# A change to a kernel

A Trainium2 kernel in raw Bass. Each change is traced through the code before it is run; then its result is given, and at the end why.

## The inputs

From the reference program:

~~~python
kernel_name = 'mk_decoder_preln_d2_seqx_r4_0ae1ba'
~~~

The reference program's inputs, by name, type and shape:

~~~text
x: float32 [2, 1024, 256]
ctx_1024: float32 [2, 77, 256]
mask_BxS2_bf0: bool [2, 77]
L0_attn_norm_w: float32 [256]
L0_attn_W_in: float32 [1024, 256]
L0_attn_conv_w: float32 [512, 1, 4]
L0_attn_conv_b: float32 [512]
L0_attn_W_x: float32 [192, 512]
L0_attn_W_dt: float32 [512, 64]
L0_attn_b_dt: float32 [512]
L0_attn_A_log: float32 [512, 64]
L0_attn_Dp: float32 [512]
L0_attn_W_out: float32 [256, 512]
L0_xattn_W_q: float32 [256, 256]
L0_xattn_W_k: float32 [256, 256]
L0_xattn_W_v: float32 [256, 256]
L0_xattn_W_o: float32 [256, 256]
L0_ffn_ln1_w: float32 [256]
L0_ffn_ln1_b: float32 [256]
L0_ffn_ln2_w: float32 [256]
L0_ffn_ln2_b: float32 [256]
L0_ffn_conv_w: float32 [256, 1, 3]
L0_ffn_attn_w: float32 [256, 768]
L0_ffn_proj_w: float32 [256, 256]
L0_ffn_router_w: float32 [256, 4]
L0_ffn_expert_wv: float32 [4, 256, 2048]
L0_ffn_expert_proj: float32 [4, 1024, 256]
L1_attn_w_qkv: float32 [768, 256]
L1_attn_w_proj: float32 [256, 256]
L1_attn_b_proj: float32 [256]
L1_xattn_W: float32 [256, 256]
L1_xattn_b: float32 [256]
L1_ffn_W1: float32 [1024, 256]
L1_ffn_b1: float32 [1024]
L1_ffn_W2: float32 [256, 1024]
L1_ffn_b2: float32 [256]
~~~

## The kernel

This version passes the check below. Parts that the changes do not touch are left out, as marked.

~~~python
from contextlib import ExitStack
import concourse.bass as bass
from concourse import mybir
F32 = mybir.dt.float32
BF16 = mybir.dt.bfloat16
I32 = mybir.dt.int32
ALU = mybir.AluOpType
ACT = mybir.ActivationFunctionType
AX = mybir.AxisListType
P = 128
B, T, D = 2, 1024, 256
N = B * T
C = D // P
W = 512
NCH = N // W
CPB = T // W
DI, DS, DC, DR = 512, 64, 4, 64
CI = DI // P
H, DK = 16, 16
S2 = 77
E_, FF = 4, 1024
TAPS = 3
EPS = 1e-5
EPS_F32 = 1.1920929e-07
NEG = -1e30
# ... lines 26 to 30 left out
    def __init__(self, sem):
        self.sem, self.base = sem, 0
    def at(self, k):
        return self.base + k
    def passed(self, k):
        self.base += k
class Core:
    def __init__(self, nc, ctx):
        self.nc, self.ctx, self.signals, self.names = nc, ctx, {}, 0
    def sb(self, name, shape, dt=F32, ctx=None):
        self.names += 1
        return (ctx or self.ctx).enter_context(self.nc.sbuf_tensor(f"{name}_{self.names}", shape, dt))
    def sig(self, name):
        if name not in self.signals:
            self.signals[name] = Signal(self.ctx.enter_context(self.nc.semaphore(name)))
        return self.signals[name]
# ... lines 47 to 58 left out
def norm(k, src, dst, centre=True, eps=EPS, weight=None, bias=None, loads=(), later=(), later_in=None, fills=()):
    nc, ps = k.nc, k.ps
# ... lines 61 to 65 left out
    with ExitStack() as ctx:
# ... lines 67 to 72 left out
        VAR = NCH
# ... lines 74 to 76 left out
        if loads:
            moved = k.sig("moved")
            @block.sync
            def _(sp):
                for to, source in loads:
                    sp.dma_start(to, source).then_inc(moved.sem, 16)
                for to, source in later:
                    sp.dma_start(to, source).then_inc(later_in.sem, 16)
                sp.wait_ge(moved.sem, moved.at(16 * len(loads)))
        @block.tensor
        def _(pe):
            if centre:
                for c in range(NCH):
# ... lines 90 to 92 left out
                    mm.then_inc(mean_ready.sem, 1)
            for c in range(NCH):
                pe.wait_ge(squared.sem, squared.at(c + 1))
                for b in range(C):
                    mm = pe.matmul(ps[:, VAR + c, :], k.inv[:, :], sq[:, c, b, :], start=(b == 0), stop=(b == C - 1))
                mm.then_inc(var_ready.sem, 1)
        @block.vector
        def _(dve):
# ... lines 101 to 105 left out
            for c in range(NCH):
                dve.wait_ge(var_ready.sem, var_ready.at(c + 1))
                dve.wait_ge(root_squared.sem, root_squared.at(c + 1))
                dve.scalar_tensor_tensor(rstd[:, c, :], ps[:, VAR + c, :], float(eps), r0sq[:, c, :],
                                         ALU.add, ALU.mult).then_inc(newton.sem, 1)
                dve.wait_ge(newton.sem, newton.at(c + 1))
                dve.tensor_scalar(rstd[:, c, :], rstd[:, c, :], -0.5, 1.5, ALU.mult, ALU.add).then_inc(corrected.sem, 1)
# ... lines 113 to 119 left out
        def _(act):
            def affine_chunk(c):
# ... lines 122 to 125 left out
                for b in range(C):
                    x = dst[:, b, c * W:(c + 1) * W]
                    act.activation(x, x, ACT.Identity, scale=weight[:, b:b + 1],
                                   bias=bias[:, b:b + 1] if bias is not None else 0.0).then_inc(normed.sem, 1)
# ... lines 130 to 133 left out
            for c in range(NCH):
                act.wait_ge(var_ready.sem, var_ready.at(c + 1))
                act.activation(r0[:, c, :], ps[:, VAR + c, :], ACT.Abs_reciprocal_sqrt,
                               bias=k.eps[:, 0:1] if eps == EPS else k.eps[:, 1:2]).then_inc(root_ready.sem, 1)
# ... lines 138 to 143 left out
        def _(pool):
            for n, (to, value) in enumerate(fills):
                pool.memset(to, value).then_inc(filled.sem, 1)
# ... lines 147 to 164 left out
    if loads:
        moved.passed(16 * len(loads))
    filled.passed(len(fills))
class Tile:
    def __init__(self, products, engine, take, rows=P, cols=W, then=None):
# ... lines 170 to 177 stand in the diff
    if pending:
        tiles = tiles + pending.tiles
    summed = k.sig("summed")
    taken = {"act": k.sig("taken_act"), "dve": k.sig("taken_dve")}
    followed, went_by = k.sig("followed"), k.sig("went_by")
    done = {"act": 0, "dve": 0}
    count = []
    for t in tiles:
        done[t.engine] += 1
        count.append(done[t.engine])
    with nc.Block() as block:
        @block.tensor
        def _(pe):
            for n, t in enumerate(tiles):
# ... lines 192 to 199 stand in the diff
                mm.then_inc(summed.sem, 1)
        def take_all(eng, name):
            for n, t in enumerate(tiles):
                if pending and name == "dve" and n == min(own, banks):
                    pending.normalise(eng)
                if t.engine == name:
                    eng.wait_ge(summed.sem, summed.at(n + 1))
                    t.take(eng, ps[0:t.rows, n % banks, 0:t.cols]).then_inc(taken[name].sem, 1)
# ... lines 208 to 214 left out
        def _(dve):
            for n, step in enumerate(beside):
# ... lines 217 to 220 left out
        if pending:
            @block.sync
            def _(sp):
                pending.fetch(sp)
    summed.passed(len(tiles))
    went_by.passed(len(beside))
    followed.passed(sum(1 for t in tiles if t.then))
    for name in taken:
# ... lines 229 to 236 stand in the diff
    return lambda eng, bank: eng.tensor_copy(dst, bank)
def steps(k, name, ops):
    chain = k.sig(name)
    with k.nc.Block() as block:
        def run(eng, mine):
            for n, (who, call) in enumerate(ops):
                if who == mine:
                    if n:
                        eng.wait_ge(chain.sem, chain.at(n))
                    call(eng).then_inc(chain.sem, 1)
            eng.wait_ge(chain.sem, chain.at(len(ops)))
        @block.vector
        def _(dve):
            run(dve, "dve")
        @block.scalar
        def _(act):
            run(act, "act")
        @block.gpsimd
        def _(pool):
            run(pool, "pool")
    chain.passed(len(ops))
# ... lines 258 to 272 left out
def mamba(k, a):
    X = k.X
    with ExitStack() as ctx:
        XN = k.sb("XN", [P, C, N], ctx=ctx)
# ... lines 277 to 281 left out
        A = k.sb("A", [P, CI, DS], ctx=ctx)
        rms_w = k.sb("rms_w", [P, C], ctx=ctx)
        norm(k, X, XN, loads=[(w_in[:], a["w_in"]), (w_x[:], a["w_x"]), (w_dt[:], a["w_dt"]), (w_out[:], a["w_out"]),
                              (vec[:], a["mamba_vec"]), (A[:], a["a_log"]), (rms_w[:], a["rms_w"])])
        add_into(k, X, XN)
        norm(k, XN, XN, centre=False, eps=EPS_F32, weight=rms_w)
# ... lines 288 to 291 left out
def mamba_batch(k, b, XN, w_in, w_x, w_dt, w_out, vec, A, diag, ctx):
    X = k.X
# ... lines 294 to 302 left out
    tiles = []
    for h in range(CPB):
        for m in range(C):
            prods = [(w_out[:, c, m * P:(m + 1) * P], du[:, c, h * W:(h + 1) * W]) for c in range(CI)]
# ... lines 307 to 309 left out
def scan_inputs(k, b, XN, w_in, w_x, w_dt, vec, A, diag, zs, u, delta, du, c_hm, c_lo, ctx):
    nc, ps = k.nc, k.ps
# ... lines 312 to 318 left out
    PAIRS, ROOM = len(LOG1P_PAIRS), 3
# ... lines 320 to 339 left out
        cols, part = slice(h * W, (h + 1) * W), slice(0, DVE_PART)
        x, e, p = delta[:, part, cols], e_[:, h, part, :], poly[:, part, :]
        n = h * SOFT_DVE
        for f, (_, b) in enumerate(LOG1P_PAIRS):
# ... lines 344 to 356 left out
        cols, part = slice(h * W, (h + 1) * W), slice(DVE_PART, CI)
# ... lines 358 to 367 left out
        for f, (_, b) in enumerate(LOG1P_PAIRS):
# ... lines 369 to 474 left out
                dve.wait_ge(summed.sem, summed.at(index["C", h, 0] + 1))
# ... lines 476 to 532 left out
def scan(k, b, A, delta, du, u, c_hm, c_lo, diag, zs, ctx):
    nc, ps = k.nc, k.ps
    UN = 4
# ... lines 536 to 549 left out
    ACC, DEC, CB = 0, 4, 7
# ... lines 551 to 572 left out
    with nc.Block() as block:
# ... lines 574 to 696 left out
        def _(pe):
# ... lines 698 to 714 left out
            def sum_states(q, i, j, part, weighed, summed):
                pe.wait_ge(weighed.sem, number(q, i, weighed.at(j + 3)))
                for c in part:
                    mm = pe.matmul(ps[:, ACC + c, :], k.ident[:, :], hc[:, j % 2, c, :], start=False, stop=False,
                                   skip_group_check=True)
                mm.then_inc(summed.sem, 1)
# ... lines 721 to 741 left out
    dbu_ready.passed(STATES)
    c_ready.passed(STATES)
    carried.passed(DS + 2)
    for s in (weighed_dve, weighed_pool, summed_dve, summed_pool):
# ... lines 746 to 797 stand in the diff
                    pe.wait_ge(weighed.sem, weighed.at(2 * s - 1))
# ... lines 799 to 806 stand in the diff
                    m = 2 * s + j // 2
                    mm = pe.matmul(ps[:, 2 * (m % 3) + j % 2, first:first + P], k.ident16[:], k.early_query[:],
# ... lines 809 to 821 stand in the diff
            scores(0)
            for s in range(NS):
                if s + 1 < NS:
                    scores(s + 1)
                sums(s)
# ... lines 827 to 833 stand in the diff
                act.activation(prob[0:krows, m % 4, :, first:W],
                               ps[0:krows, 2 * (m % 3):2 * (m % 3) + 2, first:W], ACT.Exp).then_inc(weighed.sem, 1)
        @block.vector
        def _(dve):
            for n in range(NG):
                dve.wait_ge(used.sem, used.at(ends[n]))
# ... lines 840 to 867 stand in the diff
    used.passed(NS)
# ... lines 869 to 930 stand in the diff
                    c, par = divmod(group, 2)
                    at = n * room
                    for j in range(STRIPS):
                        strip = slice(32 * j, 32 * j + 32)
                        mm = pe.matmul(ps[:, STRIPS * (f % 2) + j, at:at + m], qx[strip, par, c, t * P:(t + 1) * P],
                                       kx[strip, par, c, o:o + m], start=True, stop=True)
                        if not masked:
                            mm.then_inc(scored.sem, 1)
                    for j in range(STRIPS if masked else 0):
                        pe.matmul(ps[:, STRIPS * (f % 2) + j, at + m - P:at + m], k.ident16[:], k.late_key[:],
                                  start=False, stop=True, skip_group_check=True).then_inc(scored.sem, 1)
# ... lines 942 to 987 stand in the diff
    X = k.X
    with ExitStack() as ctx:
        XN = k.sb("XN", [P, C, N], ctx=ctx)
# ... lines 991 to 1017 stand in the diff
    with ExitStack() as ctx:
        H2 = k.sb("H2", [P, C, N], ctx=ctx)
        vec = k.sb("ffn_vec", [P, C, 4 + TAPS], ctx=ctx)
        with ExitStack() as c1:
            norm(k, X, H2, loads=[(vec[:], a["ffn_vec"])])
            HN = k.sb("HN", [P, C, N], ctx=c1)
            w = k.sb("w_attn", [P, C, 5 * D], ctx=c1)
            wo = k.sb("w_proj", [P, C, D], ctx=c1)
            rope = k.sb("rope", [P, 2, T], ctx=c1)
# ... lines 1027 to 1033 stand in the diff
                    pending = causal_batch(k, b, HN, H2, vec, w, wo, rope, qs[b], recip, pending, c2)
            project(k, [], pending=pending)
        experts(k, a, H2, vec)
def causal_batch(k, b, HN, H2, vec, w, wo, rope, q, recip, pending, ctx):
    kk = k.sb("kk", [P, C, T], ctx=ctx)
    v = k.sb("v", [P, T // P, D], ctx=ctx)
    with ExitStack() as c2:
        hc = k.sb("hc", [P, C, T], ctx=c2)
        turned = k.sb("turned_qk", [P, 2, C, T], ctx=c2)
        ops = []
        for c in range(C):
            x = HN[:, c, b * T:(b + 1) * T]
            ops.append(("dve", lambda e, c=c, x=x: e.tensor_scalar(hc[:, c, :], x, vec[:, c, 6:7], None, ALU.mult)))
# ... lines 1047 to 1049 left out
        steps(k, "chain", ops)
        tiles = []
        for h in range(CPB):
            cols = slice(h * W, (h + 1) * W)
            for n, (dst, table, into) in enumerate(((q, 0, None), (turned[:, 0], 1, q), (kk, 0, None),
                                                    (turned[:, 1], 1, kk))):
                for m in range(C):
                    prods = [(w[:, c, n * D + m * P:n * D + (m + 1) * P], hc[:, c, cols]) for c in range(C)]
                    x, y = dst[:, m, cols], into[:, m, cols] if into else None
                    tiles.append(Tile(prods, "dve", lambda e, bank, x=x, table=table, cols=cols:
                                      e.tensor_tensor(x, bank, rope[:, table, cols], ALU.mult),
                                      then=(lambda e, x=x, y=y: e.tensor_tensor(y, y, x, ALU.add)) if into else None))
            for t in range(4 * h, 4 * h + 4):
# ... lines 1063 to 1069 stand in the diff
    TT = N // P
    NT = TT + E_ - 1
    with ExitStack() as ctx:
        wv = k.sb("w_wv", [P, E_ * C * 2 * FF], ctx=ctx)
        wp = k.sb("w_down", [P, E_ * FT * D], ctx=ctx)
        HN = k.sb("HN", [P, C, N], ctx=ctx)
        rows = k.sb("rows", [P, TT, D], ctx=ctx)
        wr = k.sb("w_router", [P, C, E_], ctx=ctx)
        before = k.sb("before", [P, P], ctx=ctx)
# ... lines 1079 to 1083 left out
        norm(k, H2, HN, weight=vec[:, :, 2], bias=vec[:, :, 3],
             loads=[(wr[:], a["router"]), (before[:], a["before"]), (counts[:], a["tile_counts"]),
                    (xs, k.zeros[:].rearrange("p (a d) -> p a d", a=1).broadcast_to([P, NT, D]))],
             later=[(wv[:], a["expert_wv"]), (wp[:], a["expert_proj"])], later_in=weights_in)
# ... lines 1088 to 1093 left out
        with nc.Block() as block:
# ... lines 1095 to 1101 left out
            def _(pe):
                for h in range(NCH):
                    pe.wait_ge(gathered[h].sem, gathered[h].at(16 * W // P))
                    for t in range(W // P):
                        for c in range(C):
                            mm = pe.transpose(ps[:, 2 * h + c, t * P:(t + 1) * P],
                                              rows[:, h * (W // P) + t, c * P:(c + 1) * P], k.ident[:])
                    mm.then_inc(turned.sem, 1)
            @block.vector
            def _(dve):
                for h in range(NCH):
                    dve.wait_ge(turned.sem, turned.at(h + 1))
                    x = X[:, :, h * W:(h + 1) * W]
                    dve.tensor_tensor(x, x, ps[:, 2 * h:2 * h + 2, :], ALU.add).then_inc(added.sem, 1)
# ... lines 1116 to 1119 left out
def sort_tokens(k, X, H2, HN, wr, before, counts, rows, slot, expert):
    nc, ps = k.nc, k.ps
    TT = N // P
    NT = TT + E_ - 1
    with ExitStack() as ctx:
# ... lines 1125 to 1142 left out
        with nc.Block() as block:
            @block.tensor
            def _(pe):
# ... lines 1146 to 1149 left out
                mm.then_inc(logits_ready.sem, 1)
                def turn(g):
# ... lines 1152 to 1157 left out
                    mm.then_inc(turned.sem, 1)
# ... lines 1159 to 1165 left out
            def _(act):
                for g in range(TT // 2):
                    act.wait_ge(turned.sem, turned.at(g + 1))
                    act.activation(rows[:, 2 * g:2 * g + 2, :], ps[:, 2 + g % 6, :].rearrange("p (t d) -> p t d", t=2),
                                   ACT.Copy).then_inc(rows_in.sem, 1)
# ... lines 1171 to 1223 left out
    def __init__(self, i, c):
        self.i, self.c = i, c
    def times(self, per, extra=0):
# ... lines 1227 to 1232 left out
def run_tiles(k, wv, wp, rows, slot, expert, weights_in, NT, ctx):
    nc, ps = k.nc, k.ps
    FT = FF // P
# ... lines 1236 to 1247 left out
    pair, gated, hidden = k.sig("pair"), k.sig("gated"), k.sig("hidden")
    hid_turned, hid_copied, down = k.sig("hid_turned"), k.sig("hid_copied"), k.sig("down")
    y_copied = k.sig("y_copied")
    HID, OUT, XT = 4, 6, 7
# ... lines 1252 to 1391 left out
def linear(k, a):
    nc, ps, X = k.nc, k.ps, k.X
    with ExitStack() as ctx:
        XN = k.sb("XN", [P, C, N], ctx=ctx)
        w = k.sb("w_qkv", [P, C, 3 * D], ctx=ctx)
        wo = k.sb("w_lproj", [P, C, D], ctx=ctx)
        bias = k.sb("lbias", [P, C], ctx=ctx)
        same = k.sb("same_head", [P, P], ctx=ctx)
        norm(k, X, XN, loads=[(w[:], a["lin_qkv"]), (wo[:], a["lin_proj"]), (bias[:], a["lin_bias"]),
                              (same[:], a["same_head"])])
# ... lines 1402 to 1405 left out
        tiles = []
# ... lines 1407 to 1421 left out
        steps(k, "chain", [("dve", lambda e: e.memset(ones[:], 1.0))])
        tiles = []
# ... lines 1424 to 1434 left out
        recip = k.sb("recip", [P, 2, W], ctx=ctx)
        summed, root, root_sq = k.sig("lin_summed"), k.sig("lin_root"), k.sig("lin_root_sq")
        newton, attended = k.sig("lin_newton"), k.sig("lin_attended")
        projected, added = k.sig("lin_projected"), k.sig("lin_added")
        SUM, Z, OUT = 0, 2, 4
# ... lines 1440 to 1501 left out
def cross_one(k, a):
    nc, ps, X = k.nc, k.ps, k.X
    G = W // P
    with ExitStack() as ctx:
        XN = k.sb("XN", [P, C, N], ctx=ctx)
        w = k.sb("w_one", [P, C, D], ctx=ctx)
        bias = k.sb("one_bias", [P, C], ctx=ctx)
        cx = k.sb("cx", [P, C, B * S2], ctx=ctx)
# ... lines 1510 to 1512 left out
        steps(k, "chain", [("dve", lambda e: e.memset(ct[:], 0.0))])
        norm(k, X, XN, loads=[(w[:], a["one_w"]), (bias[:], a["one_bias"]), (cx[:], a["ctx"]),
                              (ct[0:S2, :, :], a["ctx_rows"])]
             + [(mask_in[:, b, :], a["mask"][b:b + 1, :].broadcast_to([P, S2])) for b in range(B)])
        yp = k.sb("yp", [P, C, B * S2], ctx=ctx)
        xp = k.sb("xp", [P, C, N], ctx=ctx)
        steps(k, "chain", [("dve", lambda e: e.tensor_copy(mask[:], mask_in[:])),
                           ("dve", lambda e: e.tensor_scalar(mask[:], mask[:], -3e38, 10.0, ALU.mult, ALU.mult))])
        tiles = []
# ... lines 1522 to 1532 left out
        tiles = []
# ... lines 1534 to 1544 left out
        steps(k, "chain", [("dve", lambda e: e.tensor_reduce(tflat, flat, AX.X, ALU.max)),
                           ("dve", lambda e: e.tensor_tensor(flat, flat, tb, ALU.subtract)),
                           ("act", lambda e: e.activation(flat, flat, ACT.Exp)),
                           ("dve", lambda e: e.tensor_reduce(tflat, flat, AX.X, ALU.add)),
                           ("dve", lambda e: e.reciprocal(tflat, tflat)),
                           ("dve", lambda e: e.tensor_tensor(flat, flat, tb, ALU.mult)),
                           ("dve", lambda e: e.memset(pt[:], 0.0))])
        turned, copied = k.sig("turned"), k.sig("pt_copied")
        with nc.Block() as block:
            @block.tensor
            def _(pe):
                for h in range(NCH):
                    for g in range(G):
                        mm = pe.transpose(ps[0:S2, h, g * P:(g + 1) * P], sc[:, h, g, :], k.ident[:])
                    mm.then_inc(turned.sem, 1)
            @block.scalar
            def _(act):
                for h in range(NCH):
                    act.wait_ge(turned.sem, turned.at(h + 1))
                    act.activation(pt[0:S2, h, :], ps[0:S2, h, :], ACT.Copy).then_inc(copied.sem, 1)
        turned.passed(NCH)
        copied.passed(NCH)
        tiles = []
# ... lines 1568 to 1579 left out
def feed_forward(k, a):
    X = k.X
    FT = FF // P
    with ExitStack() as ctx:
        XN = k.sb("XN", [P, C, N], ctx=ctx)
# ... lines 1585 to 1588 left out
        norm(k, X, XN, loads=[(w1[:], a["ff_w1"]), (w2[:], a["ff_w2"]), (b1[:], a["ff_b1"]), (b2[:], a["ff_b2"])])
        s = k.sb("tern_s", [P, 2], ctx=ctx)
        r = k.sb("tern_r", [P, 2], ctx=ctx)
        room = k.sb("tern_room", [P, C * FF], ctx=ctx)
        steps(k, "chain", [("dve", lambda e: e.tensor_reduce(s[:, 0:1], w1[:], AX.X, ALU.add, apply_absolute_value=True)),
                           ("dve", lambda e: e.tensor_reduce(s[:, 1:2], w2[:], AX.X, ALU.add, apply_absolute_value=True))])
        project(k, [Tile([(k.inv[:], s[:])], "dve", lambda e, bank: e.tensor_scalar(
            r[:], bank, D / (D * FF), 1e-8, ALU.mult, ALU.max), cols=2)])
        steps(k, "chain", [("dve", lambda e: e.reciprocal(r[:], r[:]))]
              + [("dve", step) for step in ternary_steps(w1[:], r[:, 0:1], room[:])])
        hid = k.sb("ff_hid", [P, FT, N], ctx=ctx)
        tiles = []
        for h in range(NCH):
            cols = slice(h * W, (h + 1) * W)
            for f in range(FT):
                prods = [(w1[:, c * FF + f * P:c * FF + (f + 1) * P], XN[:, c, cols]) for c in range(C)]
                tiles.append(Tile(prods, "act", lambda e, bank, f=f, cols=cols: e.activation(
                    hid[:, f, cols], bank, ACT.Gelu, bias=b1[:, f:f + 1])))
        project(k, tiles, beside=ternary_steps(w2[:], r[:, 1:2], room[:]))
        tiles = []
        for h in range(NCH):
            cols = slice(h * W, (h + 1) * W)
            for m in range(C):
                prods = [(w2[:, f * D + m * P:f * D + (m + 1) * P], hid[:, f, cols]) for f in range(FT)]
# ... lines 1613 to 1616 left out
def build(nc, a, out, stages=None):
    ctx = ExitStack()
    with ctx:
        k = Core(nc, ctx)
        k.ps = ctx.enter_context(nc.psum_tensor("ps", [P, 8, W], F32))
        k.X = k.sb("X", [P, C, N])
        k.ident = k.sb("ident", [P, P])
# ... lines 1624 to 1626 left out
        k.roots = k.sb("roots", [P, len(LOG1P_PAIRS)])
        k.c_rows = nc.dram_tensor("c_rows", (B, DS, T), F32).ap()
        k.b_rows = nc.dram_tensor("b_rows", (B, DS, T), F32).ap()
        k.ident16 = k.sb("ident16", [P, P], BF16)
# ... lines 1631 to 1637 stand in the diff
        with ExitStack() as setup:
            masks = k.sb("masks", [P, 2, P], ctx=setup)
            load(k, [(k.X[:], a["x"]), (k.ident[:], a["ident"]), (masks[:], a["masks"]), (k.heads[:], a["heads"])])
            steps(k, "chain", [
# ... lines 1642 to 1645 left out
            ] + [
                ("dve", lambda e, f=f, a=a: e.memset(k.roots[:, f:f + 1], a)) for f, (a, _) in enumerate(LOG1P_PAIRS)
            ] + [
                ("dve", lambda e: e.tensor_copy(k.ident16[:], k.ident[:])),
# ... lines 1650 to 1668 left out
def lay_out(i):
# ... lines 1670 to 1684 left out
    late = np.where(np.arange(P)[None, :] > np.arange(P)[:, None], NEG, 0.0).astype(np.float32)
# ... lines 1686 to 1741 left out
~~~

## The check

Each version is built for the chip and then run in the instruction-level simulator with its race detector on. The run must end, and the outputs must be finite and agree with the reference within bounds. A version can fail by a data race, a semaphore race, a deadlock, NaN or inf, wrong values, a read of memory that it has not written, or a refusal by the build. The simulator fills memory that was never written with NaN and refuses most reads of bytes that still belong to an earlier tile. The race detector takes semaphore waits and drains, with what follows from them, as order. Queue order serves between TensorE's matmuls and transposes, except in the row-tile case below; on another engine it does not order a compute instruction's write after an earlier compute instruction's read, whatever the distance. It also counts as data races, when nothing orders them, two engines on one PSUM bank and 32-partition quadrant, reads included; two matmuls from different row tiles of one tiling mode into one bank and quadrant; and two Pool instructions in which different Q7 cores both read or both write the same 16 partitions, the cores being counted from each operand's start partition. A wait on an engine's compute instruction covers its earlier compute instructions. Most reads of SBUF or PSUM bytes last written under another tensor's name are refused, padding included.

## Change 1, to the kernel above

~~~diff
--- before.py
+++ after.py
@@ -170,8 +170,9 @@
         self.products, self.engine, self.take, self.rows, self.cols = products, engine, take, rows, cols
         self.then = then
 class Pending:
-    def __init__(self, fetch, normalise, tiles, attended):
-        self.fetch, self.normalise, self.tiles, self.attended = fetch, normalise, tiles, attended
+    def __init__(self, fetch, normalise, tiles, needs, attended, pairs, fetches):
+        self.fetch, self.normalise, self.tiles, self.needs = fetch, normalise, tiles, needs
+        self.attended, self.pairs, self.fetches = attended, pairs, fetches
 def project(k, tiles, banks=8, pending=None, beside=()):
     nc, ps = k.nc, k.ps
     own = len(tiles)
@@ -192,8 +193,8 @@
                 if n >= banks:
                     old = tiles[n - banks]
                     pe.wait_ge(taken[old.engine].sem, taken[old.engine].at(count[n - banks]))
-                if n == own:
-                    pe.wait_ge(pending.attended.sem, pending.attended.at(2 * CPB * C))
+                if n >= own:
+                    pe.wait_ge(pending.attended.sem, pending.attended.at(2 * pending.needs[n - own]))
                 for i, (lhs, rhs) in enumerate(t.products):
                     mm = pe.matmul(ps[0:t.rows, n % banks, 0:t.cols], lhs, rhs, start=(i == 0),
                                    stop=(i == len(t.products) - 1))
@@ -229,8 +230,9 @@
         taken[name].passed(done[name])
     if pending:
         k.sig("fetched").passed(32)
-        k.sig("fetched_pool").passed(32 * (CPB * C - 1))
-        k.sig("attended").passed(2 * CPB * C)
+        for signal, n in pending.fetches:
+            signal.passed(32 * n)
+        k.sig("attended").passed(2 * pending.pairs)
 def copy_to(dst, func=ACT.Copy, scale=1.0):
     return lambda eng, bank: eng.activation(dst, bank, func, scale=scale)
 def dve_copy_to(dst):
@@ -746,52 +748,63 @@
         s.passed(STATES + 2)
     y_ready.passed(CPB)
     gated.passed(CPB * CI)
-def attention(k, q, kk, v, nk, causal, recip, wo, out, ctx):
+class Job:
+    def __init__(self, q, kk, v, out):
+        self.q, self.kk, self.v, self.out = q, kk, v, out
+def attention(k, jobs, nk, causal, recip, lag, wo, ctx):
     nc, ps = k.nc, k.ps
     KT = (nk + P - 1) // P
-    QT = T // P
     GROUPS = H // 4
     OSB = 4
     krows = min(P, nk)
-    qx = k.sb("qx", [P, 2, C, T], ctx=ctx)
-    kx = k.sb("kx", [P, 2, C, nk], ctx=ctx)
-    vh = k.sb("vh", [P, GROUPS, 4, KT, 2 * DK], ctx=ctx)
+    for job in jobs:
+        job.qx = k.sb("qx", [P, 2, C, T], ctx=ctx)
+        job.kx = k.sb("kx", [P, 2, C, nk], ctx=ctx)
+        job.vh = k.sb("vh", [P, GROUPS, 4, KT, 2 * DK], ctx=ctx)
     prob = k.sb("prob", [P, 4, 2, W], ctx=ctx)
-    maxima(k, q, kk, v, nk, causal, qx, kx, vh, prob, ctx)
+    maxima(k, jobs, nk, causal, prob, ctx)
     score, weighed, used, copied = k.sig("score"), k.sig("weighed"), k.sig("used"), k.sig("copied")
     stored = [k.sig(f"o_stored{n}") for n in range(OSB)]
     fetched, attended = k.sig("fetched"), k.sig("attended")
-    fetched_pool = k.sig("fetched_pool")
-    def fetch_sums(queue, here, qc, c):
+    SLOTS = recip.shape[1]
+    fetched_pool = [k.sig(f"fetched_pool{n}") for n in range(SLOTS)]
+    PAIRS = len(jobs) * CPB * C
+    places = [(e, qc, c) for e in range(len(jobs)) for qc in range(CPB) for c in range(C)]
+    def fetch_sums(queue, here, pair):
+        e, qc, c = places[pair]
         cols = slice(qc * W, (qc + 1) * W)
-        parts = k.o_rows[c, :, :, cols].rearrange("(j w) r t -> w j r t", w=2)
-        queue.dma_start(q[:, c, cols], parts[0]).then_inc(here.sem, 16)
-        queue.dma_start(recip[:, c, :], parts[1]).then_inc(here.sem, 16)
-    def normalise(dve, qc, c):
-        x = q[:, c, qc * W:(qc + 1) * W]
-        n = qc * C + c
-        if n < CPB * C - 1:
-            dve.wait_ge(fetched_pool.sem, fetched_pool.at(32 * (n + 1)))
+        parts = k.o_rows[e, c, :, :, cols].rearrange("(j w) r t -> w j r t", w=2)
+        queue.dma_start(jobs[e].q[:, c, cols], parts[0]).then_inc(here.sem, 16)
+        queue.dma_start(recip[:, pair % SLOTS, :], parts[1]).then_inc(here.sem, 16)
+    def normalise(dve, pair):
+        e, qc, c = places[pair]
+        x, inverse = jobs[e].q[:, c, qc * W:(qc + 1) * W], recip[:, pair % SLOTS, :]
+        if pair < PAIRS - 1:
+            here = fetched_pool[pair % SLOTS]
+            dve.wait_ge(here.sem, here.at(32 * (pair // SLOTS + 1)))
         else:
             dve.wait_ge(fetched.sem, fetched.at(32))
-        dve.reciprocal(recip[:, c, :], recip[:, c, :]).then_inc(attended.sem, 1)
-        dve.wait_ge(attended.sem, attended.at(2 * n + 1))
-        dve.tensor_tensor(x, x, recip[:, c, :], ALU.mult).then_inc(attended.sem, 1)
+        dve.reciprocal(inverse, inverse).then_inc(attended.sem, 1)
+        dve.wait_ge(attended.sem, attended.at(2 * pair + 1))
+        dve.tensor_tensor(x, x, inverse, ALU.mult).then_inc(attended.sem, 1)
     steps_of, ends = [], []
-    for qc in range(CPB):
-        tiles = range(min(KT, (qc + 1) * W // P) if causal else KT)
-        for group in range(GROUPS):
-            for t in tiles:
-                steps_of.append((qc, group, t, max(0, t * P - qc * W) if causal else 0, t == 0, t == tiles[-1]))
-            ends.append(len(steps_of))
+    for job in jobs:
+        for qc in range(CPB):
+            tiles = range(min(KT, (qc + 1) * W // P) if causal else KT)
+            for group in range(GROUPS):
+                for t in tiles:
+                    steps_of.append((job, qc, group, t, max(0, t * P - qc * W) if causal else 0, t == 0,
+                                     t == tiles[-1]))
+                ends.append(len(steps_of))
     NS, NG = len(steps_of), len(ends)
+    in_time = [(n - lag) // 2 for n in range(NG) if n % 2 == 1 and n >= lag]
     with ExitStack() as c2:
         osb = k.sb("osb", [P, OSB, W], ctx=c2)
         block = c2.enter_context(nc.Block())
         @block.tensor
         def _(pe):
             def scores(s):
-                qc, group, t, first, _, _ = steps_of[s]
+                job, qc, group, t, first, _, _ = steps_of[s]
                 diag = causal and t * P >= qc * W
                 c, par = divmod(group, 2)
                 if s:
@@ -799,8 +812,8 @@
                 for j in range(4):
                     m = 2 * s + j // 2
                     rows = slice(32 * j, 32 * j + 32)
-                    mm = pe.matmul(ps[0:krows, 2 * (m % 3) + j % 2, first:W], kx[rows, par, c, t * P:t * P + krows],
-                                   qx[rows, par, c, qc * W + first:(qc + 1) * W], start=True, stop=True)
+                    mm = pe.matmul(ps[0:krows, 2 * (m % 3) + j % 2, first:W], job.kx[rows, par, c, t * P:t * P + krows],
+                                   job.qx[rows, par, c, qc * W + first:(qc + 1) * W], start=True, stop=True)
                     if not diag:
                         mm.then_inc(score.sem, 1)
                 for j in range(4 if diag else 0):
@@ -809,13 +822,13 @@
                                    start=False, stop=True, skip_group_check=True)
                     mm.then_inc(score.sem, 1)
             def sums(s):
-                qc, group, t, first, opens, closes = steps_of[s]
+                job, qc, group, t, first, opens, closes = steps_of[s]
                 n = ends.index(next(e for e in ends if e > s))
                 pe.wait_ge(weighed.sem, weighed.at(2 * s + 2))
                 if opens and n >= 2:
                     pe.wait_ge(copied.sem, copied.at(n - 1))
                 for j in range(4):
-                    mm = pe.matmul(ps[32 * j:32 * j + 32, 6 + n % 2, first:W], vh[:, group, j, t, :],
+                    mm = pe.matmul(ps[32 * j:32 * j + 32, 6 + n % 2, first:W], job.vh[:, group, j, t, :],
                                    prob[:, (2 * s + j // 2) % 4, j % 2, first:W],
                                    start=opens, stop=closes, skip_group_check=True)
                 mm.then_inc(used.sem, 1)
@@ -827,7 +840,7 @@
         @block.scalar
         def _(act):
             for m in range(2 * NS):
-                first = steps_of[m // 2][3]
+                first = steps_of[m // 2][4]
                 act.wait_ge(score.sem, score.at(2 * m + 2))
                 if m >= 4:
                     act.wait_ge(used.sem, used.at(m // 2 - 1))
@@ -840,28 +853,26 @@
                 if n >= OSB:
                     dve.wait_ge(stored[n % OSB].sem, stored[n % OSB].at(16 * (n // OSB)))
                 dve.tensor_copy(osb[:, n % OSB, :], ps[:, 6 + n % 2, :]).then_inc(copied.sem, 1)
-                if n % 2 and n >= 3:
-                    normalise(dve, *divmod(n // 2 - 1, C))
+                if n % 2 == 1 and n >= lag:
+                    normalise(dve, (n - lag) // 2)
         @block.gpsimd
         def _(pool):
-            for pair in range(NG // 2 - 1):
-                pool.wait_ge(copied.sem, copied.at(2 * pair + 3))
+            for pair in range(PAIRS - 1):
                 for n in (2 * pair, 2 * pair + 1):
                     pool.wait_ge(stored[n % OSB].sem, stored[n % OSB].at(16 * (n // OSB + 1)))
-                if pair >= C:
-                    pool.wait_ge(attended.sem, attended.at(2 * (pair - C + 1)))
-                fetch_sums(pool, fetched_pool, *divmod(pair, C))
+                if pair >= SLOTS:
+                    pool.wait_ge(attended.sem, attended.at(2 * (pair - SLOTS + 1)))
+                fetch_sums(pool, fetched_pool[pair % SLOTS], pair)
         @block.sync
         def _(sp):
             for n in range(NG):
-                qc, group = divmod(n, GROUPS)
                 sp.wait_ge(copied.sem, copied.at(n + 1))
-                c, par = divmod(group, 2)
-                sp.dma_start(k.o_rows[c, :, par * DK:(par + 1) * DK, qc * W:(qc + 1) * W], osb[:, n % OSB, :])\
-                  .then_inc(stored[n % OSB].sem, 16)
+                c, par = divmod(n % GROUPS, 2)
+                qc = n // GROUPS % CPB
+                sp.dma_start(k.o_rows[n // GROUPS // CPB, c, :, par * DK:(par + 1) * DK, qc * W:(qc + 1) * W],
+                             osb[:, n % OSB, :]).then_inc(stored[n % OSB].sem, 16)
             for s in range(OSB):
                 sp.wait_ge(stored[s].sem, stored[s].at(16 * NG // OSB))
-            sp.wait_ge(attended.sem, attended.at(2 * (NG // 2 - 1)))
         c2.pop_all().close()
     score.passed(4 * NS)
     weighed.passed(2 * NS)
@@ -869,62 +880,74 @@
     copied.passed(NG)
     for s in stored:
         s.passed(16 * NG // OSB)
-    last = CPB * C - 1
-    tiles = []
-    for m in range(C):
+    late = range(in_time[-1] + 1 if in_time else 0, PAIRS)
+    def normalise_late(dve):
+        for pair in late:
+            normalise(dve, pair)
+    tiles, needs = [], []
+    for e, job in enumerate(jobs):
         for h in range(CPB):
-            prods = [(wo[:, c, m * P:(m + 1) * P], q[:, c, h * W:(h + 1) * W]) for c in range(C)]
-            tiles.append(Tile(prods, "dve", add_bank(out[:, m, h * W:(h + 1) * W])))
-    return Pending(lambda sp: fetch_sums(sp, fetched, *divmod(last, C)), lambda dve: normalise(dve, *divmod(last, C)),
-                   tiles, attended)
-def maxima(k, q, kk, v, nk, causal, qx, kx, vh, prob, ctx):
+            for m in range(C):
+                prods = [(wo[:, c, m * P:(m + 1) * P], job.q[:, c, h * W:(h + 1) * W]) for c in range(C)]
+                tiles.append(Tile(prods, "dve", add_bank(job.out[:, m, h * W:(h + 1) * W])))
+                needs.append((e * CPB + h + 1) * C)
+    fetches = [(fetched_pool[s], len(range(s, PAIRS - 1, SLOTS))) for s in range(SLOTS)]
+    return Pending(lambda sp: fetch_sums(sp, fetched, PAIRS - 1), normalise_late, tiles, needs, attended, PAIRS,
+                   fetches)
+def maxima(k, jobs, nk, causal, prob, ctx):
     nc, ps = k.nc, k.ps
-    QT = T // P
+    TILES = T // P
     STRIPS = 4
-    q_masked, k_masked, v_spread = k.sig("q_masked"), k.sig("k_masked"), k.sig("v_spread")
+    masked_act, masked_dve, v_spread = k.sig("masked_act"), k.sig("masked_dve"), k.sig("v_spread")
     scored, maxed, turned, copied = k.sig("scored"), k.sig("maxed"), k.sig("turned"), k.sig("max_copied")
     joined, max_in = k.sig("max_joined"), k.sig("max_in")
-    WIDE = [t for t in range(QT) if (t + 1) * P > W] if causal else []
-    first_wide = WIDE[0] if WIDE else QT
+    WIDE = [t for t in range(TILES) if (t + 1) * P > W] if causal else []
+    first_wide = WIDE[0] if WIDE else TILES
+    NJ = len(jobs)
     fills = []
-    for t in range(QT):
-        n = (t + 1) * P if causal else nk
-        for o in range(0, n, W):
-            m = min(W, n - o)
-            per = 4 if m <= W // 4 else 2 if m <= W // 2 else 1
-            for g in range(0, 4, per):
-                fills.append((t, o, m, W // per, range(g, g + per), causal and o + m == n))
+    for e in range(NJ):
+        for t in range(TILES):
+            n = (t + 1) * P if causal else nk
+            for o in range(0, n, W):
+                m = min(W, n - o)
+                per = 4 if m <= W // 4 else 2 if m <= W // 2 else 1
+                for g in range(0, 4, per):
+                    fills.append((e, t, o, m, W // per, range(g, g + per), causal and o + m == n))
     NF = len(fills)
-    scores_to = [STRIPS * sum(len(groups) for _, _, _, _, groups, _ in fills[:f + 1]) for f in range(NF)]
+    scores_to = [STRIPS * sum(len(groups) for _, _, _, _, _, groups, _ in fills[:f + 1]) for f in range(NF)]
     with ExitStack() as c2:
-        negmax = k.sb("negmax", [P, QT, H], ctx=c2)
-        far = k.sb("negmax_far", [P, QT, H], ctx=c2)
-        rows = k.sb("max_rows", [H, T], ctx=c2)
+        negmax = k.sb("negmax", [P, NJ, TILES, H], ctx=c2)
+        far = k.sb("negmax_far", [P, NJ, TILES, H], ctx=c2)
+        rows = k.sb("max_rows", [H, NJ, T], ctx=c2)
         block = c2.enter_context(nc.Block())
         @block.scalar
         def _(act):
-            act.activation(qx[:, 0], q, ACT.Copy, scale=k.heads[:, 0:1]).then_inc(q_masked.sem, 1)
-            act.activation(kx[:, 0], kk, ACT.Identity, scale=k.heads[:, 2:3],
-                           bias=k.heads[:, 4:5]).then_inc(k_masked.sem, 1)
+            for job in jobs:
+                act.activation(job.qx[:, 0], job.q, ACT.Copy, scale=k.heads[:, 0:1]).then_inc(masked_act.sem, 1)
+                act.activation(job.kx[:, 0], job.kk, ACT.Identity, scale=k.heads[:, 2:3],
+                               bias=k.heads[:, 4:5]).then_inc(masked_act.sem, 1)
         @block.gpsimd
         def _(pool):
-            pool.wait_ge(q_masked.sem, q_masked.at(2))
-            pool.wait_ge(k_masked.sem, k_masked.at(2))
-            pool.memset(vh[:], 1.0).then_inc(v_spread.sem, 1)
-            pool.wait_ge(v_spread.sem, v_spread.at(1))
-            for group in range(H // 4):
-                c, par = divmod(group, 2)
-                pool.tensor_copy(vh[:, group, :, :, 0:DK],
-                                 v[:].rearrange("p t (c j r d) -> p c r j t d", c=C, j=4, r=2)[:, c, par])\
-                    .then_inc(v_spread.sem, 1)
+            pool.wait_ge(masked_act.sem, masked_act.at(2 * NJ))
+            pool.wait_ge(masked_dve.sem, masked_dve.at(2 * NJ))
+            for e, job in enumerate(jobs):
+                pool.memset(job.vh[:], 1.0).then_inc(v_spread.sem, 1)
+                pool.wait_ge(v_spread.sem, v_spread.at(5 * e + 1))
+                for group in range(H // 4):
+                    c, par = divmod(group, 2)
+                    pool.tensor_copy(job.vh[:, group, :, :, 0:DK],
+                                     job.v[:].rearrange("p t (c j r d) -> p c r j t d", c=C, j=4, r=2)[:, c, par])\
+                        .then_inc(v_spread.sem, 1)
             if nk < P:
-                pool.wait_ge(v_spread.sem, v_spread.at(H // 4 + 1))
+                pool.wait_ge(v_spread.sem, v_spread.at(5 * NJ))
                 pool.memset(prob[64:P, :, :, :], 0.0).then_inc(v_spread.sem, 1)
         @block.tensor
         def _(pe):
-            pe.wait_ge(q_masked.sem, q_masked.at(2))
-            pe.wait_ge(k_masked.sem, k_masked.at(2))
-            for f, (t, o, m, room, groups, masked) in enumerate(fills):
+            for f, (e, t, o, m, room, groups, masked) in enumerate(fills):
+                qx, kx = jobs[e].qx, jobs[e].kx
+                if (t, o, groups[0]) == (0, 0, 0):
+                    pe.wait_ge(masked_act.sem, masked_act.at(2 * e + 2))
+                    pe.wait_ge(masked_dve.sem, masked_dve.at(2 * e + 2))
                 if f >= 2:
                     pe.wait_ge(maxed.sem, maxed.at(f - 1))
                 for n, group in enumerate(groups):
@@ -942,46 +965,51 @@
             pe.wait_ge(maxed.sem, maxed.at(NF))
             if WIDE:
                 pe.wait_ge(joined.sem, joined.at(1))
-            for t in range(QT):
-                mm = pe.transpose(ps[0:H, t // 4, t % 4 * P:(t % 4 + 1) * P], negmax[:, t, :], k.ident[:])
+            for n in range(NJ * TILES):
+                mm = pe.transpose(ps[0:H, n // 4, n % 4 * P:(n % 4 + 1) * P], negmax[:, n // TILES, n % TILES, :],
+                                  k.ident[:])
             mm.then_inc(turned.sem, 1)
         @block.vector
         def _(dve):
-            dve.tensor_scalar(qx[:, 1], q, k.heads[:, 1:2], None, ALU.mult).then_inc(q_masked.sem, 1)
-            dve.tensor_scalar(kx[:, 1], kk, k.heads[:, 3:4], k.heads[:, 5:6], ALU.mult, ALU.add)\
-               .then_inc(k_masked.sem, 1)
-            for f, (t, o, m, room, groups, _) in enumerate(fills):
+            for job in jobs:
+                dve.tensor_scalar(job.qx[:, 1], job.q, k.heads[:, 1:2], None, ALU.mult).then_inc(masked_dve.sem, 1)
+                dve.tensor_scalar(job.kx[:, 1], job.kk, k.heads[:, 3:4], k.heads[:, 5:6], ALU.mult, ALU.add)\
+                   .then_inc(masked_dve.sem, 1)
+            for f, (e, t, o, m, room, groups, _) in enumerate(fills):
                 per = len(groups)
                 banks = ps[:, STRIPS * (f % 2):STRIPS * (f % 2) + STRIPS, 0:per * room]\
                     .rearrange("p j (g n) -> p j g n", g=per)
-                to = (far if o else negmax)[:, t, :].rearrange("p (g j) -> p j g", j=STRIPS)
+                to = (far if o else negmax)[:, e, t, :].rearrange("p (g j) -> p j g", j=STRIPS)
                 dve.wait_ge(scored.sem, scored.at(scores_to[f]))
                 dve.tensor_reduce(to[:, :, groups[0]:groups[0] + per], banks[:, :, :, 0:m], AX.X, ALU.max,
                                   negate=True).then_inc(maxed.sem, 1)
             if WIDE:
                 dve.wait_ge(maxed.sem, maxed.at(NF))
-                dve.tensor_tensor(negmax[:, first_wide:QT, :], negmax[:, first_wide:QT, :], far[:, first_wide:QT, :],
-                                  ALU.min).then_inc(joined.sem, 1)
+                near = negmax[:, :, first_wide:TILES, :]
+                dve.tensor_tensor(near, near, far[:, :, first_wide:TILES, :], ALU.min).then_inc(joined.sem, 1)
             dve.wait_ge(turned.sem, turned.at(1))
-            dve.tensor_copy(rows[:], ps[0:H, 0:CPB, :].rearrange("p a b -> p (a b)")).then_inc(copied.sem, 1)
+            dve.tensor_copy(rows[:].rearrange("p e t -> p (e t)"),
+                            ps[0:H, 0:NJ * CPB, :].rearrange("p a b -> p (a b)")).then_inc(copied.sem, 1)
         @block.sync
         def _(sp):
             sp.wait_ge(copied.sem, copied.at(1))
-            for group in range(H // 4):
-                c, par = divmod(group, 2)
-                first = 16 * (1 - par)
-                sp.dma_start(qx[first:P:32, par, c, :], rows[4 * group:4 * group + 4, :]).then_inc(max_in.sem, 16)
-            sp.wait_ge(max_in.sem, max_in.at(16 * H // 4))
+            for e, job in enumerate(jobs):
+                for group in range(H // 4):
+                    c, par = divmod(group, 2)
+                    first = 16 * (1 - par)
+                    sp.dma_start(job.qx[first:P:32, par, c, :], rows[4 * group:4 * group + 4, e, :])\
+                      .then_inc(max_in.sem, 16)
+            sp.wait_ge(max_in.sem, max_in.at(16 * NJ * H // 4))
         c2.pop_all().close()
-    q_masked.passed(2)
-    k_masked.passed(2)
-    v_spread.passed(H // 4 + 1 + (1 if nk < P else 0))
+    masked_act.passed(2 * NJ)
+    masked_dve.passed(2 * NJ)
+    v_spread.passed(NJ * (H // 4 + 1) + (1 if nk < P else 0))
     scored.passed(scores_to[-1])
     maxed.passed(NF)
     joined.passed(1 if WIDE else 0)
     turned.passed(1)
     copied.passed(1)
-    max_in.passed(16 * H // 4)
+    max_in.passed(16 * NJ * H // 4)
 def add_bank(x):
     return lambda eng, bank: eng.tensor_tensor(x, x, bank, ALU.add)
 def cross(k, a):
@@ -991,27 +1019,25 @@
         w = [k.sb(n, [P, C, D], ctx=ctx) for n in ("wq", "wk", "wv", "wo")]
         cx = k.sb("cx", [P, C, B * S2], ctx=ctx)
         norm(k, X, XN, loads=[(cx[:], a["ctx"])] + [(t[:], a["cross_" + n]) for t, n in zip(w, "qkvo")])
-        qs = [k.sb("q", [P, C, T], ctx=ctx) for b in range(B)]
-        recip = k.sb("recip", [P, C, W], ctx=ctx)
-        pending = None
+        recip = k.sb("recip", [P, B * CPB * C, W], ctx=ctx)
+        jobs, tiles = [], []
         for b in range(B):
-            q = qs[b]
-            with ExitStack() as c2:
-                kk = k.sb("kk", [P, C, S2], ctx=c2)
-                v = k.sb("v", [P, 1, D], ctx=c2)
-                steps(k, "chain", [("dve", lambda e: e.memset(v[:], 0.0))])
-                tiles = []
-                for m in range(C):
-                    cols = slice(m * P, (m + 1) * P)
-                    for h in range(CPB):
-                        prods = [(w[0][:, c, cols], XN[:, c, b * T + h * W:b * T + (h + 1) * W]) for c in range(C)]
-                        tiles.append(Tile(prods, "act", copy_to(q[:, m, h * W:(h + 1) * W])))
-                    prods = [(w[1][:, c, cols], cx[:, c, b * S2:(b + 1) * S2]) for c in range(C)]
-                    tiles.append(Tile(prods, "dve", dve_copy_to(kk[:, m, :]), cols=S2))
-                prods = [(cx[:, c, b * S2:(b + 1) * S2], w[2][:, c, :]) for c in range(C)]
-                tiles.append(Tile(prods, "dve", dve_copy_to(v[0:S2, 0, :]), rows=S2, cols=D))
-                project(k, tiles, pending=pending)
-                pending = attention(k, q[:], kk[:], v, S2, False, recip, w[3], X[:, :, b * T:(b + 1) * T], c2)
+            kk = k.sb("kk", [P, C, S2], ctx=ctx)
+            v = k.sb("v", [P, 1, D], ctx=ctx)
+            jobs.append(Job(k.sb("q", [P, C, T], ctx=ctx)[:], kk[:], v, X[:, :, b * T:(b + 1) * T]))
+        steps(k, "chain", [("dve", lambda e, job=job: e.memset(job.v[:], 0.0)) for job in jobs])
+        for b, job in enumerate(jobs):
+            for m in range(C):
+                cols = slice(m * P, (m + 1) * P)
+                for h in range(CPB):
+                    prods = [(w[0][:, c, cols], XN[:, c, b * T + h * W:b * T + (h + 1) * W]) for c in range(C)]
+                    tiles.append(Tile(prods, "act", copy_to(job.q[:, m, h * W:(h + 1) * W])))
+                prods = [(w[1][:, c, cols], cx[:, c, b * S2:(b + 1) * S2]) for c in range(C)]
+                tiles.append(Tile(prods, "dve", dve_copy_to(job.kk[:, m, :]), cols=S2))
+            prods = [(cx[:, c, b * S2:(b + 1) * S2], w[2][:, c, :]) for c in range(C)]
+            tiles.append(Tile(prods, "dve", dve_copy_to(job.v[0:S2, 0, :]), rows=S2, cols=D))
+        project(k, tiles)
+        pending = attention(k, jobs, S2, False, recip, 9, w[3], ctx)
         project(k, [], pending=pending)
 def decoder(k, a):
     X = k.X
@@ -1027,7 +1053,7 @@
             norm(k, H2, HN, weight=vec[:, :, 0], bias=vec[:, :, 1],
                  loads=[(w[:], a["ffn_attn"]), (wo[:], a["ffn_proj"]), (rope[:], a["rope"])])
             qs = [k.sb("q", [P, C, T], ctx=c1) for b in range(B)]
-            recip = k.sb("recip", [P, C, W], ctx=c1)
+            recip = k.sb("recip", [P, 2, W], ctx=c1)
             pending = None
             for b in range(B):
                 with ExitStack() as c2:
@@ -1063,7 +1089,7 @@
                 prods = [(hc[:, c, t * P:(t + 1) * P], w[:, c, 4 * D:5 * D]) for c in range(C)]
                 tiles.append(Tile(prods, "act", copy_to(v[:, t, :]), cols=D))
         project(k, tiles, pending=pending)
-    return attention(k, q[:], kk[:], v, T, True, recip, wo, H2[:, :, b * T:(b + 1) * T], ctx)
+    return attention(k, [Job(q[:], kk[:], v, H2[:, :, b * T:(b + 1) * T])], T, True, recip, 3, wo, ctx)
 def experts(k, a, H2, vec):
     nc, ps, X = k.nc, k.ps, k.X
     FT = FF // P
@@ -1631,7 +1657,7 @@
         k.late_key = k.sb("late_key", [P, P], BF16)
         k.early_query = k.sb("early_query", [P, P], BF16)
         k.heads = k.sb("heads", [P, 6])
-        k.o_rows = nc.dram_tensor("o_rows", (C, 8, 2 * DK, T), F32).ap()
+        k.o_rows = nc.dram_tensor("o_rows", (B, C, 8, 2 * DK, T), F32).ap()
         k.zeros = k.sb("zeros", [P, D])
         k.xs = nc.dram_tensor("xs", (N + (E_ - 1) * P, D), F32).ap()
         k.ys = nc.dram_tensor("ys", (N + (E_ - 1) * P, D), F32).ap()
~~~

### Trace

**Step 1. The hunks.**
- `Pending` gains `needs`, `pairs`, `fetches`.
- `project` makes PE wait per pending tile on `attended`, and passes the fetch semaphores from `pending.fetches`.
- `attention` takes `jobs` and `lag`. It allocates `qx`, `kx`, `vh` per job, one `fetched_pool{n}` semaphore per `recip` slot, and extends `steps_of` tuples by `job`.
- The ACT index moves from 3 to 4. DVE normalises from `lag`. Pool loses its `copied` wait. SP stores into `o_rows[e, ...]` and loses its `attended` wait.
- Pending tiles become h-major with `needs`.
- `maxima` loops over jobs: `masked_act`, `masked_dve`, `v_spread` counts, `negmax`, `far`, `rows`, transposes, `max_in`.
- `cross` makes one projection and one attention over both batches, with `recip` `[P, 8, W]`. `decoder` keeps 2 slots, lag 3. `o_rows` gains a leading B.

**Step 2. Do the `needs` waits match the operands?** In cross, `places` gives pairs (0,0,0), (0,0,1), (0,1,0) up to (1,1,1), 8 in all. Tile n=0 has e=0, h=0, so `needs` is 2 and the wait is attended 4, covering pairs 0 and 1, which are qc 0 with c 0 and 1. A middle tile with e=1, h=0 has needs 6 and waits for 12, pairs 0 to 5. The last has needs 8 and waits for 16. Each `normalise(pair)` ends at 2·pair+2. In the decoder the values are 4 and 8. With `pending=None`, `len(tiles) == own`, so `n >= own` never holds and `pending.needs` is not touched.

**Step 3. Which pairs are normalised, and once each?** Cross: NG=16, lag 9, odd n 9, 11, 13, 15 give pairs 0 to 3; `in_time[-1]` is 3 and `late` is 4 to 7. Decoder: NG=8, lag 3, n 3, 5, 7 give 0 to 2 and late is 3. In `project`, `n == min(own, banks)` runs `normalise_late` at n=0 for own 0 and n=8 for the decoder's 24 tiles, ahead of the pending takes. PE's early tiles depend only on DVE takes before that point: tile 8 needs take 0. No cycle appears.

**Step 4. Fetch semaphores.** Decoder, SLOTS=2: pair 0 makes pool0 32, pair 1 makes pool1 32, pair 2 makes pool0 64. DVE waits for `32 * (pair // SLOTS + 1)`: 32, 32, 64. Pair 2 is issued after `attended` 2, and that follows DVE's wait for 32, so no two pairs fill one count together. `fetches` gives 2 and 1, hence bases advance 64 and 32. Cross: pairs 0 to 6 use seven semaphores once each, slot 7 passes `len(range(7, 7, 8))` = 0, and the last pair uses `fetched`. Two DMAs do share one count, but DVE takes only the full 32, which is what the Trainium skill's DMA page demands (the full increment means all data landed).

**Step 5. Does a fetch overwrite or read too early?** Pool waits for `stored` of 2·pair and 2·pair+1. For pair 3 these are slots 2 and 3 at 32. Store n+4 follows `copied` n+5, which follows DVE's wait on store n, so 32 means both stores landed. The removed `copied.at(2 * pair + 3)` guarded no bytes: the fetch reads DRAM and writes `q` and `recip`, neither touched by the score matmuls, which read `job.qx`. Slot reuse waits for `attended.at(2 * (pair - SLOTS + 1))`, the multiplication that read the slot.

**Step 6. Is the removed SP wait on `attended` needed?** In the decoder, SP's fetch of pair 3 writes `recip[:, 1]`, last read by `normalise(1)` at n=5 in the previous block. Does a block's end order that? The printed `cross_one` has ACT write `pt` in one block with no final wait and passes on to the next stage; `maxima` likewise ends Pool's `vh` copies without a wait. Moreover DVE's `normalise(1)` reciprocal is itself waited for by its own multiplication, and `normalise(2)` waits at 5, covering pair 1's last read (count 4) on DVE before DVE reaches the block's end. Only the final multiplication of pair 2 is left unwaited, and it touches slot 0 and another part of `q`. So slot 1 is safe given just the block join. Batch 1's pair 0 write of slot 0 comes after a whole project block and maxima block, whose waits on later DVE work cover it.

**Step 7. Fetches that no wait in the block covers (cross pairs 4 to 6).** They write `recip` slots 4 to 6 and parts of job 1's `q`, all allocated in `cross`'s `ctx`, living through `project`. Their sources are already stored; SP waits for every `stored` at 64 before `osb` goes. `normalise_late` waits for each. SP's own fetch takes slot 7 and a disjoint part.

**Step 8. `o_rows` addressing.** n=0: [0,0], rows 0:16, qc 0. n=5: `5 // 4 % 2` = 1, c 0, par 1. n=15: e 1, qc 1, c 1, par 1. The fetch uses `k.o_rows[e, c, :, :, cols]`, the same layout. The decoder's batch 1 stores reuse e=0 after `project` waited for the last fetch of batch 0.

**Step 9. `maxima`, masks and Pool.** ACT makes 2 then 4, DVE 2 then 4. PE waits for 2e+2 at `(t, o, groups[0]) == (0, 0, 0)`, met once per job. Pool: memset makes 1, four copies 5, second memset 6, equal to `5 * e + 1`; then 10. `prob[64:P]` starts at partition 64, so other Q7 cores write it; the wait at `5 * NJ` = 10 precedes it. Total passed 11.

**Step 10. `maxima`, PSUM and layout.** Cross has 16 fills, m=77, per 4, room 128; fill f uses banks 4·(f%2) to +3, and PE waits for maxed f−1 from f=2. `scores_to` unpacks seven fields and runs 16 to 256. Sixteen transposes go to banks 0 to 3 after all reductions. Transpose 8 (job 1, tile 0) lands in bank 2 column 0, flat 1024, which is `rows[:, 1, 0]`. The DMAs number 8, 128 counted. PE's reads of `qx` are finished by `turned`, then `copied`. The wide join uses three free dimensions, `negmax[:, :, first_wide:TILES, :]`, and the Trainium skill's DVE scalar-operand page names three 3-D patterns for this form; it fits.

**Step 11. Main loop.** `steps_of[m // 2][4]` is `first`, correct after the shift. NS is 16 in cross, each group one step; `ends.index` gives n=s. PSUM banks 6 and 7 alternate, with PE waiting copied n−1. DVE at n=9 waits for fetch 0, needing only stores 0 and 1, both long issued. No cycle.

**Step 12. Space and new names.** Cross: X 16, XN 16, weights 8, recip 16, both q 16, both qx 32, prob 16, osb 8, vh 4, other pieces about 10 KiB: near 145 KiB with constants, far below the limit. `recip` slots are written whole by DMA before the reciprocal; `v` is memset under its own name, then filled to row 77; `q` and `kk` are filled by the project tiles.

**Step 13. Forecast.** No fault was followed to an end. The riskiest access is SP's late fetch into a `recip` slot and `q` without the old `attended` wait; `dve.wait_ge(attended.sem, attended.at(2 * pair + 1))` together with the block's end orders it. The next is the Pool fetch of cross pairs 4 to 6, for which there is the per-slot wait in `normalise`. The version is expected to pass.

Verdict before the run: it passes the check (chance of passing: 87 in 100).

### Result

The version passed the check. It also gave the right result on a Trainium2 chip.

## Why change 1 passed

A near version failed with a semaphore race:

~~~text
SemaphoreRace: PE (I-5269) waits for semaphore $155 q_masked >= 2, which can be met by Activation (I-5244) (incremented it to 1), DVE (I-5561) (incremented it to 2) and also by DVE (I-5561) (incremented it to 2), DVE (I-5563) (incremented it to 4): on hardware the wait may pass after either.
~~~

From that version to this one (the hunks that bear on the fault; one other is left out):

~~~diff
--- before.py
+++ after.py
@@ -899,5 +899,5 @@
     TILES = T // P
     STRIPS = 4
-    q_masked, k_masked, v_spread = k.sig("q_masked"), k.sig("k_masked"), k.sig("v_spread")
+    masked_act, masked_dve, v_spread = k.sig("masked_act"), k.sig("masked_dve"), k.sig("v_spread")
     scored, maxed, turned, copied = k.sig("scored"), k.sig("maxed"), k.sig("turned"), k.sig("max_copied")
     joined, max_in = k.sig("max_joined"), k.sig("max_in")
@@ -924,11 +924,11 @@
         def _(act):
             for job in jobs:
-                act.activation(job.qx[:, 0], job.q, ACT.Copy, scale=k.heads[:, 0:1]).then_inc(q_masked.sem, 1)
+                act.activation(job.qx[:, 0], job.q, ACT.Copy, scale=k.heads[:, 0:1]).then_inc(masked_act.sem, 1)
                 act.activation(job.kx[:, 0], job.kk, ACT.Identity, scale=k.heads[:, 2:3],
-                               bias=k.heads[:, 4:5]).then_inc(k_masked.sem, 1)
+                               bias=k.heads[:, 4:5]).then_inc(masked_act.sem, 1)
         @block.gpsimd
         def _(pool):
-            pool.wait_ge(q_masked.sem, q_masked.at(2 * NJ))
-            pool.wait_ge(k_masked.sem, k_masked.at(2 * NJ))
+            pool.wait_ge(masked_act.sem, masked_act.at(2 * NJ))
+            pool.wait_ge(masked_dve.sem, masked_dve.at(2 * NJ))
             for e, job in enumerate(jobs):
                 pool.memset(job.vh[:], 1.0).then_inc(v_spread.sem, 1)
@@ -947,6 +947,6 @@
                 qx, kx = jobs[e].qx, jobs[e].kx
                 if (t, o, groups[0]) == (0, 0, 0):
-                    pe.wait_ge(q_masked.sem, q_masked.at(2 * e + 2))
-                    pe.wait_ge(k_masked.sem, k_masked.at(2 * e + 2))
+                    pe.wait_ge(masked_act.sem, masked_act.at(2 * e + 2))
+                    pe.wait_ge(masked_dve.sem, masked_dve.at(2 * e + 2))
                 if f >= 2:
                     pe.wait_ge(maxed.sem, maxed.at(f - 1))
@@ -973,7 +973,7 @@
         def _(dve):
             for job in jobs:
-                dve.tensor_scalar(job.qx[:, 1], job.q, k.heads[:, 1:2], None, ALU.mult).then_inc(q_masked.sem, 1)
+                dve.tensor_scalar(job.qx[:, 1], job.q, k.heads[:, 1:2], None, ALU.mult).then_inc(masked_dve.sem, 1)
                 dve.tensor_scalar(job.kx[:, 1], job.kk, k.heads[:, 3:4], k.heads[:, 5:6], ALU.mult, ALU.add)\
-                   .then_inc(k_masked.sem, 1)
+                   .then_inc(masked_dve.sem, 1)
             for f, (e, t, o, m, room, groups, _) in enumerate(fills):
                 per = len(groups)
~~~

The place most likely to break is the start of `maxima`, where ACT and DVE each mask both jobs while PE starts job 0 early. In the near version both engines raised `q_masked`, once per job. PE's `q_masked` wait for 2 was meant as ACT's first `qx[:, 0]` plus DVE's first `qx[:, 1]`. The message says ACT I-5244 with DVE I-5561 can meet it, and so can DVE I-5561 with I-5563, the latter likely DVE's `qx[:, 1]` for job 1. PE could then read job 0's `qx[:, 0]` before ACT had written it. `k_masked` had the same form; the message does not name it.

This version counts each engine alone: ACT raises only `masked_act`, DVE only `masked_dve`, and PE waits for `2 * e + 2` on both. A count of 2 now means that this engine's two results for job 0 are done, and 4 adds job 1's. The rule behind the message: an increment that the wait does not count, and that can replace one that it counts, must be ordered after the wait or after the increments that it counts.

In the kernel before the change one job gave `q_masked` one increment per engine, so 2 could only mean both. Pool's wait for the full total was equally unambiguous. The version passed the simulator and separately gave the right result on the chip.

The trace in hindsight. The forecast was right. Step 9 decided it, though thinly: it counts "ACT makes 2 then 4, DVE 2 then 4" and PE's 2e+2 correctly, but never asks whether one engine's increments could stand in for the other's, the risk that the near version shows. Recounted: `needs` 2, 4, 6, 8 in cross; `late` 4 to 7; fetch totals 64 and 32 in the decoder; `v_spread` 11; scores 16 to 256; `max_in` 128. Step 6 rests partly on what a block's end orders, which no printed line defines. The pass settles for the checker its doubt over the removed SP wait on `attended`, and that of steps 5 and 7 over the earlier Pool fetches and those of cross pairs 4 to 6.

To carry over. When a stage that two engines signal through one semaphore is repeated for several jobs and a consumer waits for a partial count, check whether one engine's later increments can replace the other's missing one; a count per engine removes the doubt.
